# A change to a kernel

A Trainium2 kernel in raw Bass. Each change is traced through the code before it is run; then its result is given, and at the end why.

## The inputs

From the reference program:

~~~python
kernel_name = 'mk_gnn_ffn_d2_gnn_r16_2277e5'
~~~

The reference program's inputs, by name, type and shape:

~~~text
x: float32 [3125, 256]
src: int32 [100000]
dst: int32 [100000]
L0_gnn_W1: float32 [256, 256]
L0_gnn_a_src1: float32 [8, 32]
L0_gnn_a_dst1: float32 [8, 32]
L0_gnn_b1: float32 [256]
L0_gnn_W2: float32 [256, 256]
L0_gnn_a_src2: float32 [1, 256]
L0_gnn_a_dst2: float32 [1, 256]
L0_gnn_b2: float32 [256]
L0_ffn_gamma: float32 [256]
L0_ffn_beta: float32 [256]
L0_ffn_Wr: float32 [256, 8]
L0_ffn_br: float32 [8]
L0_ffn_W1: float32 [8, 256, 512]
L0_ffn_b1: float32 [8, 512]
L0_ffn_W2: float32 [8, 512, 256]
L0_ffn_b2: float32 [8, 256]
L1_gnn_Wq: float32 [256, 256]
L1_gnn_bq: float32 [256]
L1_gnn_Wk: float32 [256, 256]
L1_gnn_bk: float32 [256]
L1_gnn_Wv: float32 [256, 256]
L1_gnn_bv: float32 [256]
L1_gnn_Wp: float32 [256, 256]
L1_gnn_bp: float32 [256]
L1_gnn_ln_g: float32 [256]
L1_gnn_ln_b: float32 [256]
L1_gnn_W1: float32 [1024, 256]
L1_gnn_b1: float32 [1024]
L1_gnn_W2: float32 [256, 1024]
L1_gnn_b2: float32 [256]
L1_ffn_sW1: float32 [256, 256]
L1_ffn_sb1: float32 [256]
L1_ffn_sW2: float32 [256, 128]
L1_ffn_sb2: float32 [128]
L1_ffn_sW3: float32 [128, 256]
L1_ffn_sb3: float32 [256]
L1_ffn_eW1: float32 [4, 256, 128]
L1_ffn_eb1: float32 [4, 128]
L1_ffn_eW2: float32 [4, 128, 64]
L1_ffn_eb2: float32 [4, 64]
L1_ffn_eW3: float32 [4, 64, 256]
L1_ffn_eb3: float32 [4, 256]
L1_ffn_gW: float32 [256, 4]
L1_ffn_gb: float32 [4]
~~~

## The kernel

This version passes the check below. Parts that the changes do not touch are left out, as marked.

~~~python
from contextlib import ExitStack
import concourse.bass as bass
from concourse import mybir
P = 128
N = 3125
NT = -(-N // P)
NP = NT * P
LAST = N - (NT - 1) * P
F = 256
KF = F // P
HEADS = 8
E = 100000
EP = 125
EJ = E // EP
KEYS = 1024
# ... lines 16 to 24 stand in the diff
TN = TC * P
TH = TN // 2
NTC = NT // TC
AHEAD = max(CH, TN)
EPS = 1e-5
F32 = mybir.dt.float32
U32 = mybir.dt.uint32
BF16 = mybir.dt.bfloat16
ALU = mybir.AluOpType
ACT = mybir.ActivationFunctionType
AX = mybir.AxisListType
RMAX = bass.bass_isa.ReduceOp.max
class Chain:
    def __init__(self, eng, sem):
        self.eng, self.sem, self.n, self.base = eng, sem, 0, 0
    def __call__(self, ins):
        ins.then_inc(self.sem, 1)
        self.n += 1
        self.eng.wait_ge(self.sem, self.base + self.n)
class Core:
    def __init__(self, nc, ctx):
        self.nc, self.ctx, self.count, self.used = nc, ctx, 0, []
    def lasting_sem(self, name):
        self.count += 1
        return self.nc.alloc_semaphore(name=f"{name}_{self.count}")
    def sem(self, name):
        self.count += 1
        self.used.append(self.nc.alloc_semaphore(name=f"{name}_{self.count}"))
        return self.used[-1]
# ... lines 54 to 58 left out
    def sb(self, ctx, name, shape, dt=F32):
        self.count += 1
        return ctx.enter_context(self.nc.sbuf_tensor(f"{name}_{self.count}", shape, dt))
    def ps(self, ctx, name, shape, dt=F32):
        self.count += 1
        return ctx.enter_context(self.nc.psum_tensor(f"{name}_{self.count}", shape, dt))
def stage_load(core, x_in):
    nc = core.nc
    X, ident, onescol = core.X, core.ident, core.ones
    with ExitStack() as ctx:
        s_xpad, s_x, s_id = (core.sem(n) for n in ("x_pad_cleared", "x_in", "ident"))
        with nc.Block() as block:
# ... lines 71 to 77 left out
            def _(dve):
                nc.vector.memset(X[:, NT - 1, :], 0.0).then_inc(s_xpad, 1)
                nc.vector.memset(onescol[:, :], 1.0)
                nc.vector.memset(core.XT[:, :, NP:NP + AHEAD], 0.0)
            @block.gpsimd
            def _(pool):
                nc.gpsimd.memset(ident[:, :], 0.0).then_inc(s_id, 1)
                pool.wait_ge(s_id, 1)
                nc.gpsimd.affine_select(out=ident[:, :], in_=ident[:, :], compare_op=ALU.not_equal, fill=1.0,
                                        base=0, pattern=[[-1, P]], channel_multiplier=1).then_inc(s_id, 1)
# ... lines 88 to 99 stand in the diff
    nc, ident = core.nc, core.ident
    I32 = mybir.dt.int32
    TURNS = MERGES - ROW_BITS
    with ExitStack() as ctx:
        ids = core.sb(ctx, "edge_ids", [P, 2, EJ + NT], I32)
        part = core.sb(ctx, "parts", [P, 3, EJ + NT], I32)
        low = core.sb(ctx, "key_low", [P, EJ + NT])
        other = core.sb(ctx, "keys_other", [P, KEYS])
        row = core.sb(ctx, "row_number", [P, 4], I32)
        bit = core.sb(ctx, "row_bits", [P, TURNS + 1], I32)
        sign = core.sb(ctx, "row_signs", [P, TURNS + 1])
        flip = core.sb(ctx, "sign_diagonals", [P, TURNS, P])
        high = core.sb(ctx, "upper_keys", [P, 512])
        cols = core.ps(ctx, "by_column", [P, 2, 512])
        rows = core.ps(ctx, "by_row", [P, 2, 512])
        s_pad, s_ids, s_num, s_dve, s_sign, s_flip, s_cmp, s_cols, s_rows, s_high = (core.sem(n) for n in (
            "ids_padded", "ids_in", "numbers_made", "dve", "signs_made", "diagonals_made", "compared", "by_column", "by_row",
# ... lines 117 to 123 left out
        flat_cols = cols[:, :, :].rearrange("p b n -> p (b n)")
        with nc.Block() as block:
            @block.sync
            def _(sp):
                sp.wait_ge(s_pad, 2)
                for r, e in enumerate((src, dst)):
                    sp.dma_start(ids[0:EP, r, 0:EJ], e.rearrange("(p j) -> p j", p=EP)).then_inc(s_ids, 16)
                sp.wait_ge(s_ids, 32)
            @block.gpsimd
            def _(pool):
                nc.gpsimd.iota(row[:, 0:1], pattern=[[0, 1]], base=0, channel_multiplier=1).then_inc(s_num, 1)
                for r in range(2):
                    nc.gpsimd.iota(ids[:, r, EJ:EJ + NT], pattern=[[1, NT]], base=0, channel_multiplier=NT).then_inc(s_num, 1)
            @block.scalar
            def _(act):
                act.wait_ge(s_sign, 1)
                for q in range(TURNS):
                    nc.scalar.activation(flip[:, q, :], ident[:, :], ACT.Copy, scale=sign[:, q:q + 1]).then_inc(s_flip, 1)
                for q in range(TURNS):
                    for b in range(2):
                        act.wait_ge(s_cols, 2 * q + b + 1)
                        nc.scalar.copy(high[:, b * 256:(b + 1) * 256].rearrange("p (g m) -> p g m", m=1 << q),
                                       pairs(cols[:, b, :], 1 << q)[:, :, 1, :]).then_inc(s_high, 1)
                    act.wait_ge(s_rows, 2 * q + 1)
                    nc.scalar.copy(high[:, :], rows[:, 1, :]).then_inc(s_high, 1)
            @block.tensor
            def _(pe):
                pe.wait_ge(s_flip, TURNS)
                for k in range(ROW_BITS + 1, MERGES + 1):
                    a = keys if merged(k - 1) % 2 else other
                    pe.wait_ge(s_cmp, 2 * merged(k - 1))
                    for g in range(KEYS // P):
                        ins = nc.tensor.matmul(cols[:, g // 4, g % 4 * P:(g % 4 + 1) * P], a[:, g * P:(g + 1) * P],
# ... lines 157 to 160 left out
                    a = keys if n % 2 else other
                    pe.wait_ge(s_cmp, 2 * n)
                    for g in (4, 5, 6, 7, 0, 1, 2, 3):
                        ins = nc.tensor.transpose(rows[:, g // 4, g % 4 * P:(g % 4 + 1) * P], a[:, g * P:(g + 1) * P],
# ... lines 165 to 168 left out
            def _(dve):
                link = Chain(dve, s_dve)
                nc.vector.memset(ids[:, 0, 0:EJ], 0).then_inc(s_pad, 1)
                nc.vector.memset(ids[:, 1, 0:EJ], 4000).then_inc(s_pad, 1)
                dve.wait_ge(s_num, 3)
                link(nc.vector.tensor_scalar(row[:, 1:2], row[:, 0:1], 1, None, ALU.logical_shift_right))
                link(nc.vector.tensor_tensor(row[:, 2:3], row[:, 0:1], row[:, 1:2], ALU.bitwise_xor))
                for q in range(TURNS):
                    nc.vector.tensor_scalar(bit[:, q:q + 1], row[:, 2:3], q, 1, ALU.logical_shift_right, ALU.bitwise_and)
                link(nc.vector.tensor_scalar(bit[:, TURNS:TURNS + 1], row[:, 0:1], 1, None, ALU.bitwise_and))
# ... lines 179 to 192 stand in the diff
                n = 0
                for k in range(1, MERGES + 1):
                    q = k - ROW_BITS - 1
                    for j in range(q, -1, -1):
                        a, out, m = (keys, other, 1 << j) if n % 2 else (other, keys, 1 << j)
                        if j == q:
                            dve.wait_ge(s_cols, 2 * q + 2)
                            dve.wait_ge(s_high, 3 * q + 2)
                            compare(out, pairs(flat_cols, m)[:, :, 0, :], high[:, :].rearrange("p (g m) -> p g m", m=m), m)
# ... lines 202 to 205 left out
                    for j in range(min(k, ROW_BITS) - 1, -1, -1):
                        a, out, m = (keys, other, 1 << j) if n % 2 else (other, keys, 1 << j)
                        if q >= 0 and j == ROW_BITS - 1:
                            dve.wait_ge(s_rows, 2 * q + 2)
                            dve.wait_ge(s_high, 3 * q + 3)
                            compare(out, rows[:, 0:1, :], high[:, :].unsqueeze(1), m)
                        else:
                            dve.wait_ge(s_cmp, 2 * n)
                            hi = pairs(a[:, :], m)[:, :, 1, ::-1] if j == k - 1 else pairs(a[:, :], m)[:, :, 1, :]
                            compare(out, pairs(a[:, :], m)[:, :, 0, :], hi, m)
                        n += 1
                dve.wait_ge(s_cmp, 2 * n)
    core.stage_ends()
# ... lines 219 to 225 stand in the diff
        count16 = core.sb(ctx, "step_number_16", [P, STEPS], F16)
        ones16 = core.sb(ctx, "ones_16", [P, P], BF16)
        tile = core.sb(ctx, "tile_number", [P, G])
        lasti = core.sb(ctx, "last_key", [P, 2, G], I32)
        last = core.sb(ctx, "last_block", [P, 2, G])
        past = core.sb(ctx, "tile_is_past", [P, G, STEPS], BF16)
        ended = core.sb(ctx, "tile_ends_by", [P, G, NB], BF16)
        tnow = core.sb(ctx, "tile_of_step", [P, STEPS], F16)
        pick = core.sb(ctx, "step_takes_tile", [P, 4, STEPS])
# ... lines 235 to 243 stand in the diff
            @block.gpsimd
            def _(pool):
                nc.gpsimd.iota(count[:, :], pattern=[[1, STEPS]], base=0, channel_multiplier=0,
                               allow_small_or_imprecise_dtypes=True).then_inc(s_num, 1)
                nc.gpsimd.iota(tile[:, :], pattern=[[1, G]], base=0, channel_multiplier=G,
                               allow_small_or_imprecise_dtypes=True).then_inc(s_num, 1)
            @block.tensor
# ... lines 251 to 257 stand in the diff
                for g in range(G):
                    pe.wait_ge(s_ended, g + 1)
                    ins = nc.tensor.matmul(bps[:, 0:NB], ones16[:, :], ended[:, g, :], start=(g == 0), stop=(g == G - 1))
# ... lines 261 to 268 stand in the diff
            def _(dve):
                link = Chain(dve, s_dve)
                nc.vector.memset(ones16[:, :], 1.0)
# ... lines 272 to 278 stand in the diff
                    nc.vector.tensor_scalar(past[:, g, :], count16[:, :], last[:, 1, g:g + 1], None, ALU.is_gt).then_inc(s_past, 1)
                for g in range(G):
# ... lines 281 to 308 stand in the diff
                link(nc.vector.tensor_copy(s_of[:, :], cut[:, 1, :]))
    core.stage_ends()
def stage_counts(core, d_of, s_of, at_step, at_block):
    nc, C = core.nc, core.C
    F16, G = mybir.dt.float16, SET // TURN
# ... lines 314 to 401 stand in the diff
    core.stage_ends()
def stage_edges(core, src, dst):
    with ExitStack() as ctx:
        keys = core.sb(ctx, "keys", [P, KEYS])
# ... lines 406 to 412 stand in the diff
def stage_norm(core, src, dst, gamma=None, beta=None, times=1, park=None):
    nc, XT, ident = core.nc, core.XT, core.ident
    with ExitStack() as ctx:
        stats = core.sb(ctx, "stats", [P, NT, 6])
        mv = core.sb(ctx, "mean_and_variance", [P, NT, 2])
        std = core.sb(ctx, "std", [P, NT])
        gb = core.sb(ctx, "gamma_beta", [P, 2, KF])
        flip = core.ps(ctx, "flip", [P, 8, 512])
        s_gb, s_stats, s_dve, s_std, s_norm, s_flip, s_park = (core.sem(n) for n in (
            "gamma_in", "stats_made", "dve", "std_made", "tile_normed", "flipped", "parked"))
        s_evac = [core.sem("evacuated_by_vector"), core.sem("evacuated_by_scalar")]
        turns = [(k, t0, min(4, NT - t0)) for t0 in range(0, NT, 4) for k in range(KF)]
        def evacuate(eng, mine):
            if gamma is not None:
                eng.wait_ge(s_gb, 32)
            for n, (k, t0, m) in enumerate(turns):
# ... lines 429 to 431 left out
                out, bank = XT[:, k, t0 * P:(t0 + m) * P], flip[:, n % 8, 0:m * P]
                if gamma is None:
                    ins = nc.scalar.copy(out, bank) if mine else nc.vector.tensor_copy(out, bank)
                elif mine:
                    ins = nc.scalar.activation(out, bank, ACT.Identity, scale=gb[:, 0, k:k + 1], bias=gb[:, 1, k:k + 1])
                else:
                    ins = nc.vector.tensor_scalar(out, bank, gb[:, 0, k:k + 1], gb[:, 1, k:k + 1], ALU.mult, ALU.add)
                ins.then_inc(s_evac[mine], 1)
        with nc.Block() as block:
# ... lines 441 to 453 left out
            def _(dve):
                link = Chain(dve, s_dve)
                a = src
                for n in range(times):
# ... lines 458 to 465 left out
                    link(nc.vector.tensor_scalar(std[:, :], mv[:, :, 1], EPS, None, ALU.add))
                    dve.wait_ge(s_std, n + 1)
                    link(nc.vector.reciprocal(std[:, :], std[:, :]))
                    for t in range(NT):
                        nc.vector.tensor_scalar(dst[:, t, :], a[:, t, :], mv[:, t, 0:1], std[:, t:t + 1],
                                                ALU.subtract, ALU.mult).then_inc(s_norm, 1)
# ... lines 472 to 480 left out
            def _(pe):
                for n, (k, t0, m) in enumerate(turns):
# ... lines 483 to 490 left out
def stage_gat_weights(core, g, W, a_src, a_dst, H):
    nc, XT = core.nc, core.XT
    D = F // H
    R = g.rep
    wx, wdb, msg, kap, bias = g.wx, g.wdb, g.msg, g.kap, g.bias
    with ExitStack() as ctx:
# ... lines 497 to 506 left out
        proj = core.ps(ctx, "proj", [P, 8, 512])
        s_w, s_dve, s_wx, s_proj, s_h, s_pad, s_top, s_all, s_bias, s_exp = (core.sem(n) for n in (
            "w_in", "dve", "wx_made", "projected", "h_made", "pad_made", "top_made", "greatest_made", "bias_made", "exp_made"))
        with nc.Block() as block:
# ... lines 511 to 517 left out
            def _(pool):
                nc.gpsimd.memset(pad[:, :], 0.0).then_inc(s_pad, 1)
                pool.wait_ge(s_pad, 1)
                nc.gpsimd.affine_select(out=pad[:, :], in_=pad[:, :], compare_op=ALU.is_ge, fill=-1e30, base=N - 1,
                                        pattern=[[-P, NT]], channel_multiplier=-1).then_inc(s_pad, 1)
# ... lines 523 to 525 left out
            def _(dve):
# ... lines 527 to 531 left out
                nc.vector.tensor_copy(wdb[:, :, :, :], wd[:, :, :].unsqueeze(3).to_broadcast([P, KF, H, P])).then_inc(s_wx, 1)
# ... lines 533 to 539 left out
                nc.vector.tensor_scalar(bias[:, :], allm[:, :], -0.8, BIAS_K, ALU.mult, ALU.add).then_inc(s_bias, 1)
# ... lines 541 to 546 left out
            def _(act):
                for t in range(NT):
                    act.wait_ge(s_proj, t + 1)
                    nc.scalar.copy(h[:, t, :], proj[:, t % 8, 0:F + H]).then_inc(s_h, 1)
# ... lines 551 to 568 left out
def load_counts(core, sp, cbuf, s_c, s_used, per, start=0):
    nc, C = core.nc, core.C
    rows = C[0:CELLS, 0:1].rearrange("(l t p d) o -> l p t (d o)", t=ST, p=P, d=NP)
    def load(slot, part, cols):
        sp.dma_start(cbuf[:, slot, :, :], rows[part][:, :, cols]).then_inc(s_c[slot], 16)
# ... lines 574 to 583 left out
def wait_counts(eng, s_c, i, u, part):
    n = u * NL + part
    eng.wait_ge(s_c[n % 2], (i * NL + n // 2 + 1) * 16)
def stage_gat_aggregate(core, g, b, H):
# ... lines 588 to 598 left out
    with ExitStack() as ctx:
# ... lines 600 to 610 left out
        acc = core.ps(ctx, "acc", [P, 4, 512])
        row = core.ps(ctx, "row", [P, 4, 512])
        s_c = [core.sem("counts_in") for _ in range(2)]
        s_b, s_set, s_relu, s_mx, s_wo, s_row, s_exp, s_rho, s_w, s_used, s_free, s_den, s_div, s_act, s_ey, s_y = (
            core.sem(n) for n in (
# ... lines 616 to 626 left out
        def stack(m):
# ... lines 628 to 631 left out
            nc.scalar.copy(to[r:r + D, j // 4, :], sums[o:o + D, j // 2, :]).then_inc(s_den, 1)
        def divide(dve, m, c):
            if m == 0:
                dve.wait_ge(s_den, (c + 1) * (2 * H))
            if m < 4:
                part = den[:, m // 2, m % 2 * (CH // 2):(m % 2 + 1) * (CH // 2)]
                nc.vector.reciprocal(part, part).then_inc(s_div, 1)
            else:
                dve.wait_ge(s_div, c * 5 + 4)
                nc.vector.tensor_tensor(y[:, :, :], y[:, :, :], den[:, :, :], ALU.mult).then_inc(s_div, 1)
# ... lines 642 to 652 left out
        def add_parts(pool, c):
            pool.wait_ge(s_ey, c + 1)
            nc.gpsimd.tensor_tensor(core.XT_all[:, :, bass.ds(c * CH, CH)], y[:, :, :], ey[:, :, :], ALU.add).then_inc(s_y, 1)
        with nc.Block() as block:
# ... lines 657 to 661 left out
            def _(pe):
                nc.tensor.sem_inc(s_used, WR)
# ... lines 664 to 667 left out
                with pe.Fori(0, NCH // 2) as i:
                    for u in range(2):
                        c = 2 * i + u
                        for n in range(per):
# ... lines 672 to 675 left out
                            if t == 0 and j % 2 == 0:
                                pe.wait_ge(s_free, c * 4 + j // 2 + 1)
# ... lines 678 to 685 left out
            def _(act):
                nc.scalar.sem_inc(s_exp, 1)
                nc.scalar.sem_inc(s_free, 4)
# ... lines 689 to 693 left out
                with act.Fori(0, NCH // 2) as i:
                    for u in range(2):
# ... lines 696 to 698 left out
                        for t in range(NT):
# ... lines 700 to 707 left out
                            if t == STACK_AT:
                                act.wait_ge(s_free, c * 4 + 4)
# ... lines 710 to 719 left out
                        for q in range(4):
                            act.wait_ge(s_used, WR + c * per + (NT - 1) * H + 2 * q + 2)
                            nc.scalar.copy(sums[:, q, :], acc[:, q, 0:CH]).then_inc(s_free, 1)
                act.wait_ge(s_free, NCH * 4 + 4)
                act.wait_ge(s_y, NCH + 1)
# ... lines 725 to 728 left out
            def _(pool):
                nc.gpsimd.sem_inc(s_y, 1)
                nc.gpsimd.sem_inc(s_wo, 1)
                with pool.Fori(0, NCH // 2) as i:
                    for u in range(2):
                        c = 2 * i + u
                        for t in range(NT):
                            for q, j in enumerate(others):
# ... lines 737 to 741 left out
                                nc.gpsimd.tensor_tensor(w[:, n % WR, :], mx[:, m % MR, :], cbuf[:, (u * NL + t // ST) % 2, t % ST, :],
                                                        ALU.mult).then_inc(s_wo, 1)
# ... lines 744 to 746 left out
                pool.wait_ge(s_y, NCH + 2)
            @block.vector
            def _(dve):
                nc.vector.sem_inc(s_w, 1)
                nc.vector.memset(less[:, :], -1.0).then_inc(s_set, 1)
                nc.vector.memset(sums[:, :, :], 1.0).then_inc(s_set, 1)
                nc.vector.tensor_scalar(nkap[:, :, :], kap[:, :, :], -1.0, None, ALU.mult).then_inc(s_set, 1)
                dve.wait_ge(s_exp, H + 1)
                bound_rho(0)
                with dve.Fori(0, NCH // 2) as i:
                    for u in range(2):
                        c = 2 * i + u
                        dve.wait_ge(s_rho, c + 1)
                        for n in range(per):
# ... lines 761 to 768 left out
                            nc.vector.scalar_tensor_tensor(out=w[:, n % WR, :], in0=rho[:, u, j, :], scalar=kap[:, t, j:j + 1],
                                                           in1=cbuf[:, (u * NL + t // ST) % 2, t % ST, :],
                                                           op0=ALU.max, op1=ALU.mult).then_inc(s_w, 1)
# ... lines 772 to 775 left out
                dve.wait_ge(s_rho, NCH + 1)
# ... lines 777 to 786 left out
def stage_gat_one_head(core, g, b):
# ... lines 788 to 791 left out
    with ExitStack() as ctx:
# ... lines 793 to 800 left out
        acc = core.ps(ctx, "acc", [P, TC, 512])
        row = core.ps(ctx, "row", [P, 2, 512])
        s_c = [core.sem("counts_in") for _ in range(NL)]
        s_b, s_less, s_row, s_exp, s_rho, s_w, s_used, s_inv, s_raw, s_act, s_ey, s_elu, s_y = (core.sem(n) for n in (
# ... lines 805 to 816 left out
        with nc.Block() as block:
            @block.sync
            def _(sp):
                rows = core.C[0:CELLS, 0:1].rearrange("(l t p d) o -> l p t (d o)", t=ST, p=P, d=NP)
                sp.dma_start(brow[:, :], b.partition_broadcast(P)).then_inc(s_b, 16)
                for n in range(NL):
                    sp.dma_start(cbuf[:, n, :, :], rows[n][:, :, 0:TN]).then_inc(s_c[n], 16)
                with sp.Fori(1, NTC) as i:
                    for n in range(NL):
                        sp.wait_ge(s_used, i * NT - NT + ST * (n + 1))
                        sp.dma_start(cbuf[:, n, :, :], rows[n][:, :, bass.ds(i * TN, TN)]).then_inc(s_c[n], 16)
# ... lines 828 to 858 left out
            def _(pool):
                nc.gpsimd.sem_inc(s_y, 1)
                nc.gpsimd.memset(less[:, :], -1.0).then_inc(s_less, 1)
                with pool.Fori(0, NTC) as i:
                    pool.wait_ge(s_ey, i + 1)
                    nc.gpsimd.tensor_tensor(y[:, :, :], y[:, :, :], ey[:, :, :], ALU.add).then_inc(s_elu, 1)
                    pool.wait_ge(s_elu, i + 1)
                    nodes = X[:, bass.ds(i * TC, TC), :]
                    nc.gpsimd.tensor_tensor(nodes, nodes, y[:, :, :], ALU.add).then_inc(s_y, 1)
                pool.wait_ge(s_y, NTC + 1)
            @block.vector
            def _(dve):
                nc.vector.sem_inc(s_raw, 1)
# ... lines 872 to 874 left out
                with dve.Fori(0, NTC) as i:
                    dve.wait_ge(s_rho, i + 1)
                    for t in range(NT):
# ... lines 878 to 881 left out
                        nc.vector.scalar_tensor_tensor(out=w[:, t % WR, :], in0=rho[:, :, :].rearrange("p h d -> p (h d)"),
                                                       scalar=kap[:, t, 0:1], in1=cbuf[:, t // ST, t % ST, :],
                                                       op0=ALU.max, op1=ALU.mult).then_inc(s_w, 1)
# ... lines 885 to 888 left out
                    nc.vector.reciprocal(inv[:, :], acc[:, :, F]).then_inc(s_inv, 1)
# ... lines 890 to 896 left out
def stage_ones_off(core):
    nc, C = core.nc, core.C
    with ExitStack() as ctx:
        d = core.sb(ctx, "diagonal", [P, NT])
        s_in, s_sub, s_out = core.sem("diag_in"), core.sem("diag_less"), core.sem("diag_out")
        diag = bass.AP(C.tensor, 0, [[NP + 1, NP], [1, 1]]).rearrange("(p t) o -> p t o", p=P)
        with nc.Block() as block:
            @block.sync
            def _(sp):
                sp.dma_start(d[:, :].unsqueeze(2), diag, allow_slow_non_contiguous=True).then_inc(s_in, 16)
                sp.wait_ge(s_sub, 1)
                sp.dma_start(diag, d[:, :].unsqueeze(2), allow_slow_non_contiguous=True).then_inc(s_out, 16)
                sp.wait_ge(s_out, 16)
            @block.vector
            def _(dve):
                dve.wait_ge(s_in, 16)
                nc.vector.tensor_scalar(d[:, :], d[:, :], -1.0, None, ALU.add).then_inc(s_sub, 1)
# ... lines 914 to 916 left out
        ins = nc.vector.max(vals[:, t, :], L[:, t, :])
    link(ins)
    for t in range(NT):
        ins = nc.vector.max_index(ids[:, t, :], vals[:, t, :], L[:, t, :])
# ... lines 921 to 932 left out
def stage_route(core, Wr, br, b2, wf, E_, softmax_first):
    nc, XT, X, ident = core.nc, core.XT, core.X, core.ident
    EL = 8
    with ExitStack() as ctx:
# ... lines 937 to 941 left out
        ids = core.sb(ctx, "ids", [P, NT, 8], U32)
        idf = core.sb(ctx, "ids_f", [P, NT, 2])
        iota = core.sb(ctx, "iota", [P, E_])
        w = core.sb(ctx, "pair", [P, NT, 2])
        hot = core.sb(ctx, "hot", [P, 2, NT, E_])
# ... lines 947 to 950 left out
        s_w, s_lg, s_dve, s_pair, s_e, s_iota, s_wf, s_tp, s_wft, s_bias, s_add = (core.sem(n) for n in (
            "w_in", "logits_made", "dve", "pair_made", "exp_made", "iota", "wf_made", "flipped", "wft_made", "bias_made", "added"))
        with nc.Block() as block:
# ... lines 954 to 988 left out
            def _(dve):
# ... lines 990 to 1016 left out
                for t in range(NT):
                    dve.wait_ge(s_bias, t + 1)
                    nc.vector.tensor_tensor(X[:, t, :], X[:, t, :], tp[:, t % 7, 0:F], ALU.add).then_inc(s_add, 1)
# ... lines 1020 to 1023 left out
def stage_nets(core, nets, wf=None, out_bias=None):
    nc, XT, X = core.nc, core.XT, core.X
    with ExitStack() as ctx:
        tiles, nload = [], 0
# ... lines 1028 to 1037 left out
        width = max(-(-l[5] // P) for t in tiles for l in t[:-1])
# ... lines 1039 to 1045 left out
        s_w, s_up, s_act, s_down, s_y, s_dve, s_x = (core.sem(n) for n in (
# ... lines 1047 to 1055 left out
        with nc.Block() as block:
# ... lines 1057 to 1068 left out
            def _(pe):
                pe.wait_ge(s_w, 16 * nload)
                nc.tensor.sem_inc(s_down, 1)
                with pe.Fori(0, NTC) as i:
# ... lines 1073 to 1088 left out
                    def down_step(e):
                        wt, _, _, nk, kp, _ = tiles[e][-1]
                        pe.wait_ge(s_act, i * NU + last_of[(e, len(tiles[e]) - 2)] + 2)
# ... lines 1092 to 1110 left out
            def _(act):
                act.wait_ge(s_w, 16 * nload)
                nc.scalar.sem_inc(s_act, 1)
# ... lines 1114 to 1125 left out
            def _(dve):
                link = Chain(dve, s_dve)
                dve.wait_ge(s_w, 16 * nload)
                nc.vector.sem_inc(s_y, 1)
                nc.vector.sem_inc(s_x, 1)
# ... lines 1131 to 1155 left out
def stage_kv(core, a, ks, msg):
    nc, XT = core.nc, core.XT
    HD, H, R = 32, 8, 4
    with ExitStack() as ctx:
# ... lines 1160 to 1167 left out
        ps = core.ps(ctx, "proj", [P, 8, 512])
        s_w, s_w4, s_ps, s_whole, s_left, s_second, s_ks, s_v, s_one = (core.sem(n) for n in (
# ... lines 1170 to 1257 left out
def stage_attention(core, a, ks, msg):
    nc, XT = core.nc, core.XT
    D, H = 32, 8
# ... lines 1261 to 1276 left out
    sums, den, num = whole[:, 0:4, :], whole[:, 4:6, :], whole[:, 6:8, :]
    stack_at, recip_at = 1, 18
    with ExitStack() as ctx:
# ... lines 1280 to 1285 left out
        acc = core.ps(ctx, "acc", [P, 4, 512])
        sc = core.ps(ctx, "scores", [P, SR, 2, 512])
        s_c = [core.sem("counts_in") for _ in range(2)]
        s_b, s_ten, s_wq, s_w4, s_sc, s_read, s_ex, s_cl, s_w, s_used, s_free, s_y, s_div, s_left, s_second, s_q, s_den = (
# ... lines 1290 to 1320 left out
        def divide(dve, m, c):
# ... lines 1322 to 1325 left out
            if m < 4:
                part = den[:, m // 2, m % 2 * (CH // 2):(m % 2 + 1) * (CH // 2)]
# ... lines 1328 to 1482 left out
def stage_out_proj(core, a, T, parked):
    nc, XT, X = core.nc, core.XT, core.X
    with ExitStack() as ctx:
        w = core.sb(ctx, "w_p", [P, KF, F])
        bp = core.sb(ctx, "b_p", [P, F])
        ps = core.ps(ctx, "proj", [P, 8, 512])
# ... lines 1489 to 1534 left out
        stage_norm(core, core.X, T, park=parked)
    with ExitStack() as c:
        ks = core.sb(c, "k_stacks", [P, 8, NP], BF16)
        msg = core.sb(c, "values", [P, NT, 4, 96])
# ... lines 1539 to 1559 left out
def stage_store(core, out):
    nc, X = core.nc, core.X
    s_out = core.sem("stored")
# ... lines 1563 to 1569 left out
def program(nc, a, out):
    with ExitStack() as ctx:
        core = Core(nc, ctx)
        core.X = core.sb(ctx, "x", [P, NT, F])
        core.XT_all = core.sb(ctx, "xt", [P, KF, CH + NP + AHEAD])
        core.XT = core.XT_all[:, :, CH:CH + NP + AHEAD]
        core.ident = core.sb(ctx, "identity", [P, P])
        core.ones = core.sb(ctx, "ones", [P, P])
        core.C = nc.dram_tensor("edge_counts", (CELLS, 1), F32, kind="Internal").ap()
# ... lines 1579 to 1608 left out
~~~

## The check

Each version is built for the chip and then run in the instruction-level simulator with its race detector on. The run must end, and the outputs must be finite and agree with the reference within bounds. A version can fail by a data race, a semaphore race, a deadlock, NaN or inf, wrong values, a read of memory that it has not written, or a refusal by the build. The simulator fills memory that was never written with NaN and refuses most reads of bytes that still belong to an earlier tile.

## Change 1, to the kernel above

~~~diff
--- before.py
+++ after.py
@@ -16,9 +16,8 @@
 CELLS = NP * NP
 CH = 400
 NCH = NP // CH
-NB = NCH * NT
 PAD = 16384000
-STEPS = 1024
+STEPS = 1216
 ST = 5
 NL = NT // ST
 TC = 5
@@ -88,12 +87,18 @@
     core.stage_ends()
 MERGES = 17
 ROW_BITS = 10
+WIDE = 200
+NWIDE = NP // WIDE
+NB = NWIDE * NT
+SPAN = 32768
 SET = 16
 TURN = 4
-BANKS = 5
+GROUP = 5
+RING = 2 * GROUP
+DEPTH = 4
+RAN = DEPTH * SET
 ROW = 24
-IN_TABLE = "made on the chip from 807 tiles and 200 blocks, in 16 bits without a sign"
-GROUP = 5
+IN_TABLE = "made on the chip from 807 tiles and 400 blocks, in 16 bits without a sign"
 def merged(k):
     return k * (k + 1) // 2
 def stage_sort(core, src, dst, keys):
@@ -179,14 +184,14 @@
                 nc.vector.tensor_scalar(sign[:, :], bit[:, :], -2.0, 1.0, ALU.mult, ALU.add).then_inc(s_sign, 1)
                 nc.vector.memset(other[:, EJ + NT:KEYS], float(PAD))
                 dve.wait_ge(s_ids, 32)
-                link(nc.vector.tensor_scalar(part[:, 0, :], ids[:, 1, :], 2622, None, ALU.mult))
+                link(nc.vector.tensor_scalar(part[:, 0, :], ids[:, 1, :], 5243, None, ALU.mult))
                 link(nc.vector.tensor_scalar(part[:, 1, :], part[:, 0, :], 20, None, ALU.logical_shift_right))
                 link(nc.vector.tensor_scalar(part[:, 2, :], ids[:, 0, :], 7, None, ALU.logical_shift_right))
                 link(nc.vector.scalar_tensor_tensor(out=low[:, :], in0=ids[:, 1, :], scalar=float(P), in1=ids[:, 0, :],
                                                     op0=ALU.mult, op1=ALU.add))
-                link(nc.vector.scalar_tensor_tensor(out=low[:, :], in0=part[:, 2, :], scalar=float(65536 - P), in1=low[:, :],
+                link(nc.vector.scalar_tensor_tensor(out=low[:, :], in0=part[:, 2, :], scalar=float(SPAN - P), in1=low[:, :],
                                                     op0=ALU.mult, op1=ALU.add))
-                link(nc.vector.scalar_tensor_tensor(out=other[:, 0:EJ + NT], in0=part[:, 1, :], scalar=float(NT * 65536 - CH * P),
+                link(nc.vector.scalar_tensor_tensor(out=other[:, 0:EJ + NT], in0=part[:, 1, :], scalar=float(NT * SPAN - WIDE * P),
                                                     in1=low[:, :], op0=ALU.mult, op1=ALU.add))
                 dve.wait_ge(s_sign, 1)
                 link(nc.vector.tensor_scalar(other[:, :], other[:, :], sign[:, TURNS:TURNS + 1], None, ALU.mult))
@@ -219,7 +224,7 @@
 def stage_steps(core, keys, d_of, s_of, at_step, at_block):
     nc = core.nc
     G = KEYS // P
-    H = STEPS // 2
+    H = STEPS // 4
     I32, F16 = mybir.dt.int32, mybir.dt.float16
     with ExitStack() as ctx:
         count = core.sb(ctx, "step_number", [P, STEPS])
@@ -235,9 +240,8 @@
         block_of = core.sb(ctx, "block_of_step", [P, STEPS])
         rel = core.sb(ctx, "key_in_block", [P, STEPS], I32)
         cut = core.sb(ctx, "cut", [P, 2, STEPS], I32)
-        tps = core.ps(ctx, "tile_counts", [P, 2, 512])
+        tps = core.ps(ctx, "tile_counts", [P, 4, 512])
         bps = core.ps(ctx, "block_counts", [P, 512])
-        kps = core.ps(ctx, "step_keys", [P, 2, 512])
         s_num, s_dve, s_past, s_ended, s_tps, s_bps, s_pick, s_kps = (core.sem(n) for n in (
             "numbers_made", "dve", "past_made", "ended_made", "tiles_counted", "blocks_counted", "picks_made", "keys_picked"))
         with nc.Block() as block:
@@ -251,7 +255,7 @@
             def _(pe):
                 for g in range(G):
                     pe.wait_ge(s_past, g + 1)
-                    for h in range(2):
+                    for h in range(4):
                         ins = nc.tensor.matmul(tps[:, h, 0:H], ones16[:, :], past[:, g, h * H:(h + 1) * H],
                                                start=(g == 0), stop=(g == G - 1))
                 ins.then_inc(s_tps, 1)
@@ -261,8 +265,8 @@
                 ins.then_inc(s_bps, 1)
                 for g in range(G):
                     pe.wait_ge(s_pick, g + 1)
-                    for h in range(2):
-                        ins = nc.tensor.matmul(kps[:, h, 0:H], keys[:, g * P:(g + 1) * P], pick[:, g % 4, h * H:(h + 1) * H],
+                    for h in range(4):
+                        ins = nc.tensor.matmul(tps[:, h, 0:H], keys[:, g * P:(g + 1) * P], pick[:, g % 4, h * H:(h + 1) * H],
                                                start=(g == 0), stop=(g == G - 1))
                     ins.then_inc(s_kps, 1)
             @block.vector
@@ -272,7 +276,7 @@
                 link(nc.vector.tensor_copy(lasti[:, 0, :], keys[:, P - 1::P]))
                 dve.wait_ge(s_num, 2)
                 nc.vector.tensor_copy(count16[:, :], count[:, :])
-                link(nc.vector.tensor_scalar(lasti[:, 1, :], lasti[:, 0, :], 16, None, ALU.logical_shift_right))
+                link(nc.vector.tensor_scalar(lasti[:, 1, :], lasti[:, 0, :], 15, None, ALU.logical_shift_right))
                 link(nc.vector.tensor_copy(last[:, 0, :], lasti[:, 1, :]))
                 link(nc.vector.tensor_tensor(last[:, 1, :], last[:, 0, :], tile[:, :], ALU.add))
                 for g in range(G):
@@ -281,28 +285,34 @@
                     nc.vector.tensor_scalar(ended[:, g, :], count16[:, 0:NB], last[:, 0, g:g + 1], None, ALU.is_ge
                                             ).then_inc(s_ended, 1)
                 dve.wait_ge(s_tps, 1)
-                link(nc.vector.tensor_copy(tnow[:, :].rearrange("p (h n) -> p h n", h=2), tps[:, :, 0:H]))
+                link(nc.vector.tensor_copy(tnow[:, :].rearrange("p (h n) -> p h n", h=4), tps[:, :, 0:H]))
                 for g in range(G):
                     if g >= 4:
                         dve.wait_ge(s_kps, g - 3)
                     nc.vector.tensor_scalar(pick[:, g % 4, :], tnow[:, :], tile[:, g:g + 1], None, ALU.is_equal).then_inc(s_pick, 1)
                 link(nc.vector.tensor_tensor(block_of[:, :], count[:, :], tnow[:, :], ALU.subtract))
-                turns = block_of[0:1, :].rearrange("p (n g s) -> p n g s", g=SET // TURN, s=TURN)
-                nc.vector.tensor_scalar(at_step[:, :, SET:SET + SET // TURN], turns[:, :, :, TURN - 1], 1.0, float(NB + BANKS),
-                                        ALU.add, ALU.min)
-                link(nc.vector.tensor_scalar(cut[0:1, 0, :], block_of[0:1, :], 205.0, None, ALU.mult))
-                link(nc.vector.tensor_scalar(cut[0:1, 1, :], cut[0:1, 0, :], 10, None, ALU.logical_shift_right))
-                link(nc.vector.scalar_tensor_tensor(out=at_step[:, :, 0:SET], in0=cut[0:1, 1, :].rearrange("p (n s) -> p n s", s=SET),
-                                                    scalar=float(-BANKS), in1=block_of[0:1, :].rearrange("p (n s) -> p n s", s=SET),
-                                                    op0=ALU.mult, op1=ALU.add))
+                sets, turns = "p (n s) -> p n s", "p (n g s) -> p n g s"
+                for q, shift in ((0, 10), (1, 11)):
+                    link(nc.vector.tensor_scalar(cut[0:1, 0, :], block_of[0:1, :], 205.0, None, ALU.mult))
+                    link(nc.vector.tensor_scalar(cut[0:1, 1, :], cut[0:1, 0, :], shift, None, ALU.logical_shift_right))
+                    if q == 0:
+                        group = cut[0:1, 1, :].rearrange(turns, g=SET // TURN, s=TURN)[:, :, :, TURN - 1]
+                        link(nc.vector.tensor_scalar(at_step[:, :, SET:SET + SET // TURN], group, 1.0, None, ALU.add))
+                link(nc.vector.scalar_tensor_tensor(out=cut[0:1, 0, :], in0=cut[0:1, 1, :], scalar=float(-RING),
+                                                    in1=block_of[0:1, :], op0=ALU.mult, op1=ALU.add))
+                link(nc.vector.scalar_tensor_tensor(out=at_step[:, :, 0:SET], in0=cut[0:1, 0, :].rearrange(sets, s=SET),
+                                                    scalar=float(GROUP), in1=cut[0:1, 0, :].rearrange(sets, s=SET),
+                                                    op0=ALU.is_ge, op1=ALU.add))
                 dve.wait_ge(s_bps, 1)
-                nc.vector.scalar_tensor_tensor(out=at_block[:, :, 0:NT], in0=bps[0:1, 0:NB].rearrange("p (c t) -> p c t", t=NT),
-                                               scalar=float(2 * SET + 1), in1=count[0:1, 0:NB].rearrange("p (c t) -> p c t", t=NT),
-                                               op0=ALU.add, op1=ALU.add)
+                groups = "p (c l t) -> p c l t"
+                nc.vector.scalar_tensor_tensor(
+                    out=at_block[:, :, 0:NT // GROUP], in0=bps[0:1, 0:NB].rearrange(groups, t=GROUP, c=NWIDE)[:, :, :, GROUP - 1],
+                    scalar=float(RAN + 1), in1=count[0:1, 0:NB].rearrange(groups, t=GROUP, c=NWIDE)[:, :, :, GROUP - 1],
+                    op0=ALU.add, op1=ALU.add)
                 dve.wait_ge(s_kps, G)
                 link(nc.vector.scalar_tensor_tensor(
-                    out=rel[:, :].rearrange("p (h n) -> p h n", h=2), in0=block_of[:, :].rearrange("p (h n) -> p h n", h=2),
-                    scalar=-65536.0, in1=kps[:, :, 0:H], op0=ALU.mult, op1=ALU.add))
+                    out=rel[:, :].rearrange("p (h n) -> p h n", h=4), in0=block_of[:, :].rearrange("p (h n) -> p h n", h=4),
+                    scalar=float(-SPAN), in1=tps[:, :, 0:H], op0=ALU.mult, op1=ALU.add))
                 link(nc.vector.tensor_scalar(cut[:, 0, :], rel[:, :], 7, None, ALU.arith_shift_right))
                 link(nc.vector.tensor_scalar(cut[:, 1, :], rel[:, :], P - 1, None, ALU.bitwise_and))
                 link(nc.vector.tensor_scalar(d_of[:, :], cut[:, 0, :], 2000.0, -1.0, ALU.min, ALU.max))
@@ -314,88 +324,98 @@
     PER = NT // GROUP
     rows = C[0:CELLS, 0:1].rearrange("(l t p d) o -> l p t (d o)", t=GROUP, p=P, d=NP)
     with ExitStack() as ctx:
-        num = core.sb(ctx, "column_number", [P, CH])
-        num4 = core.sb(ctx, "column_number_fourfold", [P, CH, TURN], F16)
-        hot_s = core.sb(ctx, "src_one_hot", [P, 2, SET // TURN, P, TURN], BF16)
-        hot_d = core.sb(ctx, "dst_one_hot", [P, 2, SET // TURN, CH, TURN], BF16)
-        zero = core.sb(ctx, "zero", [P, CH])
-        zero16 = core.sb(ctx, "zero_16", [P, CH], BF16)
-        out = core.sb(ctx, "counts_out", [P, 2, GROUP, CH])
-        acc = core.ps(ctx, "acc", [P, BANKS, 512])
-        s_num, s_zero, s_hs, s_hd, s_step, s_free, s_copy, s_clr = (core.sem(n) for n in (
-            "numbers_made", "zero_made", "src_hot", "dst_hot", "step_added", "bank_free", "block_copied", "dve"))
+        num = core.sb(ctx, "column_number", [P, WIDE])
+        num4 = core.sb(ctx, "column_number_fourfold", [P, WIDE, TURN], F16)
+        hot_s = core.sb(ctx, "src_one_hot", [P, DEPTH, G, P, TURN], BF16)
+        hot_d = core.sb(ctx, "dst_one_hot", [P, DEPTH, G, WIDE, TURN], BF16)
+        zero = core.sb(ctx, "zero", [P, GROUP, WIDE])
+        zero16 = core.sb(ctx, "zero_16", [P, 512], BF16)
+        out = core.sb(ctx, "counts_out", [P, 2, GROUP, WIDE])
+        acc = core.ps(ctx, "acc", [P, RING + 2, 256])
+        s_num, s_zero, s_hs, s_hd, s_step, s_free, s_copy, s_four = (core.sem(n) for n in (
+            "numbers_made", "zero_made", "src_hot", "dst_hot", "step_added", "group_free", "group_copied", "fourfold_made"))
         s_out = [core.sem("group_stored") for _ in range(2)]
+        def bank_half(n, h):
+            _, values = nc.values_load_multi_w_load_instructions(
+                at_step[0:1, bass.ds(n, 1), h * 8:h * 8 + 8], engines=[mybir.EngineType.PE], min_val=0, max_val=RING,
+                skip_runtime_bounds_check_because=IN_TABLE)
+            return list(values)
+        def turns(n):
+            _, values = nc.values_load_multi_w_load_instructions(
+                at_step[0:1, bass.ds(n, 1), SET:SET + G], engines=[mybir.EngineType.PE], min_val=1, max_val=NB // GROUP + 2,
+                skip_runtime_bounds_check_because=IN_TABLE)
+            return list(values)
         with nc.Block() as block:
             @block.gpsimd
             def _(pool):
-                nc.gpsimd.iota(num[:, :], pattern=[[1, CH]], base=0, channel_multiplier=0,
+                nc.gpsimd.iota(num[:, :], pattern=[[1, WIDE]], base=0, channel_multiplier=0,
                                allow_small_or_imprecise_dtypes=True).then_inc(s_num, 1)
             @block.sync
             def _(sp):
                 for u in range(2):
                     nc.sync.sem_inc(s_out[u], 16)
-                def store(c, l, u, n):
-                    sp.wait_ge(s_copy, n)
-                    sp.dma_start(rows[l][:, :, bass.ds(c * CH, CH)], out[:, u, :, :]).then_inc(s_out[u], 16)
-                with sp.Fori(0, NCH // 2) as i:
+                with sp.Fori(0, NWIDE // 2) as i:
                     for m in range(2 * PER):
-                        store(2 * i + m // PER, m % PER, m % 2, i * (2 * NT) + (m + 1) * GROUP)
+                        sp.wait_ge(s_copy, i * (2 * PER) + m + 1)
+                        cols = bass.ds((2 * i + m // PER) * WIDE, WIDE)
+                        sp.dma_start(rows[m % PER][:, :, cols], out[:, m % 2, :, :]).then_inc(s_out[m % 2], 16)
                 for u in range(2):
-                    sp.wait_ge(s_out[u], NB // GROUP // 2 * 16 + 16)
+                    sp.wait_ge(s_out[u], NB // RING * 16 + 16)
             @block.scalar
             def _(act):
                 act.wait_ge(s_zero, 1)
-                with act.Fori(0, NCH // 2) as i:
+                with act.Fori(0, NWIDE // 2) as i:
                     for v in range(2):
-                        c = 2 * i + v
                         _, done = nc.values_load_multi_w_load_instructions(
-                            at_block[0:1, bass.ds(c, 1), 0:NT], engines=[mybir.EngineType.Activation], min_val=1, max_val=STEPS + 2 * SET,
-                            skip_runtime_bounds_check_because=IN_TABLE)
-                        for t in range(NT):
-                            m = v * PER + t // GROUP
-                            b = v * NT + t
-                            if t % GROUP == 0:
-                                act.wait_ge(s_out[m % 2], i * (PER * 16) + (m // 2 + 1) * 16)
-                            act.wait_ge(s_step, done[t])
-                            nc.scalar.copy(out[:, m % 2, t % GROUP, :], acc[:, t % BANKS, 0:CH]).then_inc(s_copy, 1)
-                            act.wait_ge(s_copy, i * (2 * NT) + b + 1)
-                            nc.scalar.copy(acc[:, t % BANKS, 0:CH], zero[:, :]).then_inc(s_free, 1)
+                            at_block[0:1, bass.ds(2 * i + v, 1), 0:PER], engines=[mybir.EngineType.Activation],
+                            min_val=1, max_val=STEPS + RAN, skip_runtime_bounds_check_because=IN_TABLE)
+                        for l in range(PER):
+                            m = v * PER + l
+                            group = acc[:, m % 2 * (GROUP + 1):m % 2 * (GROUP + 1) + GROUP, 0:WIDE]
+                            act.wait_ge(s_out[m % 2], i * (PER * 16) + (m // 2 + 1) * 16)
+                            act.wait_ge(s_step, done[l])
+                            nc.scalar.copy(out[:, m % 2, :, :], group).then_inc(s_copy, 1)
+                            act.wait_ge(s_copy, i * (2 * PER) + m + 1)
+                            nc.scalar.copy(group, zero[:, :, :]).then_inc(s_free, 1)
             @block.tensor
             def _(pe):
                 pe.wait_ge(s_zero, 2)
-                for b in range(BANKS):
-                    ins = nc.tensor.matmul(acc[:, b, 0:CH], zero16[:, 0:P], zero16[:, :], start=True, stop=True)
-                ins.then_inc(s_free, BANKS)
-                nc.tensor.sem_inc(s_step, 2 * SET)
-                with pe.Fori(0, STEPS // SET // 2) as i:
-                    for u in range(2):
-                        n = 2 * i + u
-                        _, bank = nc.values_load_multi_w_load_instructions(
-                            at_step[0:1, bass.ds(n, 1), 0:SET], engines=[mybir.EngineType.PE], min_val=0, max_val=BANKS - 1,
-                            skip_runtime_bounds_check_because=IN_TABLE)
-                        _, turn = nc.values_load_multi_w_load_instructions(
-                            at_step[0:1, bass.ds(n, 1), SET:SET + G], engines=[mybir.EngineType.PE], min_val=1, max_val=NB + BANKS,
-                            skip_runtime_bounds_check_because=IN_TABLE)
+                for b in range(RING // 2 + 1):
+                    ins = nc.tensor.matmul(acc[:, 2 * b:2 * b + 2, :], zero16[:, 0:P], zero16[:, :].rearrange("p (b n) -> p b n", b=2),
+                                           start=True, stop=True)
+                ins.then_inc(s_free, 2)
+                nc.tensor.sem_inc(s_step, RAN)
+                with pe.Fori(0, STEPS // RAN) as i:
+                    bank = bank_half(i * DEPTH, 0) + bank_half(i * DEPTH, 1)
+                    turn = turns(i * DEPTH)
+                    for u in range(DEPTH):
+                        n = i * DEPTH + u
                         pe.wait_ge(s_hs, n + 1)
                         pe.wait_ge(s_hd, n + 1)
+                        next_bank, next_turn = [], []
                         for m in range(SET):
                             g, s = m // TURN, m % TURN
                             if s == 0:
                                 pe.wait_ge(s_free, turn[g])
-                            nc.tensor.matmul(acc[:, bass.ds(bank[m], 1), 0:CH], hot_s[:, u, g, :, s], hot_d[:, u, g, :, s],
+                            nc.tensor.matmul(acc[:, bass.ds(bank[m], 1), 0:WIDE], hot_s[:, u, g, :, s], hot_d[:, u, g, :, s],
                                              start=False, stop=False, skip_group_check=True).then_inc(s_step, 1)
+                            if u + 1 < DEPTH and m in (4, 8):
+                                next_bank += bank_half(n + 1, m // 4 - 1)
+                            if u + 1 < DEPTH and m == 12:
+                                next_turn = turns(n + 1)
+                        bank, turn = next_bank, next_turn
             @block.vector
             def _(dve):
-                nc.vector.memset(zero[:, :], 0.0).then_inc(s_zero, 1)
+                nc.vector.memset(zero[:, :, :], 0.0).then_inc(s_zero, 1)
                 nc.vector.memset(zero16[:, :], 0.0).then_inc(s_zero, 1)
                 dve.wait_ge(s_num, 1)
-                nc.vector.tensor_copy(num4[:, :, :], num[:, :].unsqueeze(2).to_broadcast([P, CH, TURN])).then_inc(s_clr, 1)
-                dve.wait_ge(s_clr, 1)
-                with dve.Fori(0, STEPS // SET // 2) as i:
-                    for u in range(2):
-                        n = 2 * i + u
+                nc.vector.tensor_copy(num4[:, :, :], num[:, :].unsqueeze(2).to_broadcast([P, WIDE, TURN])).then_inc(s_four, 1)
+                dve.wait_ge(s_four, 1)
+                with dve.Fori(0, STEPS // RAN) as i:
+                    for u in range(DEPTH):
+                        n = i * DEPTH + u
                         dve.wait_ge(s_step, n * SET + SET)
-                        for hot, of, width, made in ((hot_s, s_of, P, s_hs), (hot_d, d_of, CH, s_hd)):
+                        for hot, of, width, made in ((hot_s, s_of, P, s_hs), (hot_d, d_of, WIDE, s_hd)):
                             value = of[:, bass.ds(n * SET, SET)].rearrange("p (g s) -> p g s", s=TURN).unsqueeze(2)
                             nc.vector.tensor_tensor(hot[:, u, :, :, :], num4[:, 0:width, :].unsqueeze(1).to_broadcast([P, G, width, TURN]),
                                                     value.to_broadcast([P, G, width, TURN]), ALU.is_equal).then_inc(made, 1)
@@ -406,7 +426,7 @@
         d_of = core.sb(ctx, "dst_of", [P, STEPS], mybir.dt.float16)
         s_of = core.sb(ctx, "src_of", [P, STEPS], mybir.dt.float16)
         at_step = core.sb(ctx, "block_at_step", [1, STEPS // SET, ROW], mybir.dt.uint16)
-        at_block = core.sb(ctx, "steps_at_block", [1, NCH, 32], mybir.dt.uint16)
+        at_block = core.sb(ctx, "steps_at_group", [1, NWIDE, 8], mybir.dt.uint16)
         stage_sort(core, src, dst, keys)
         stage_steps(core, keys, d_of, s_of, at_step, at_block)
         stage_counts(core, d_of, s_of, at_step, at_block)
~~~

### Trace

1. The diff in order.
- Constants: STEPS becomes 1216. New WIDE=200, NWIDE=16, NB=16·25=400, SPAN=32768, GROUP=5, RING=10, DEPTH=4, RAN=64. BANKS goes.
- `stage_sort`: key formula (5243, SPAN, WIDE).
- `stage_steps`: H=304, `tps` has 4 banks and replaces `kps`, shift 15, new `at_step` and `at_block` arithmetic.
- `stage_counts`: `acc` [P,12,256], four-deep one-hot buffers, ACT copies by group, semaphores s_step, s_free, s_copy and s_out, table loads split in halves.
- `stage_edges`: `at_block` [1,16,8].

2. Sort keys. Is `ids*5243 >> 20` equal to d//200, and exact in fp32? At d=199 the product is 1043357 < 1048576, giving 0. At d=3199 it is 16772357 < 2^24, and divided by 2^20 it gives 15. The pad value 4000 gives 20972000, above 2^24 but even, so representable, giving 20. The pad key is 20·(819200−25600)+512000 = 16384000, exactly PAD. A real key is block·32768 + (d%200)·128 + s%128; its low part is at most 25599 < 32768, and its largest value is under 400·32768 = 13107200. Ordering and exactness hold.

3. Is STEPS enough? Real keys are 100000+3200 = 103200, filling 806.25 tiles, so tiles 0..806. Blocks are 0..399. Step number is tile+block, at most 806+399 = 1205 < 1216. PAD>>15 is 500, so tile 806 ends at step 1306 and the trailing steps stay in it with block up to 1215−806 = 409. Integers up to 1215 are exact in fp16. 1216/16=76 sets and 1216/64=19 trips, both whole.

4. `tps` reuse. Could PE overwrite `tps` before DVE has read it? DVE runs `link(nc.vector.tensor_copy(tnow...tps[:, :, 0:H]))`, which waits for completion, and only then increments s_pick. PE waits `pe.wait_ge(s_pick, g + 1)` before the first matmul with start=True. The edge exists. Four regions of 304 columns each lie in their own bank, so a start flag clears only its own. DVE reads again after `s_kps` reaches 8. Banks: 4+1 of 8.

5. Table arithmetic. `205*b >> 10` is b//5 while b·0.000195 < 0.2, so through 409; `>> 11` is b//10 likewise through 409. The turn is b//5+1, at most 82, equal to `NB // GROUP + 2`. For b=7, cut is 7, and (7>=5)+7 = 8; for b=409 the remainder is 9 and the slot is 10, equal to max_val RING. Is `cut[0:1, 0, :]` overwritten while `group` is being read? `group` views row 1, and every write and read there is linked. The int32 operands stay small.

6. `at_block`. Its view splits 400 as c=16, l=5, t=5 and takes t=4, shape [1,16,5], matching `0:NT // GROUP`. For the last block of a group, the last step index is b+bps[b], so s_step must reach 64+b+bps[b]+1; `RAN + 1` plus count plus bps gives that. The largest is 64+1206 = 1270 ≤ 1280. One operand is PSUM, the other SBUF, which is legal.

7. Keys by step: rel = key − 32768·block. A key of a later block gives rel ≥ 32768−25599 at least from a differing block? Corrected: a later block adds a whole 32768 to a low part of 0 or more, so rel ≥ 32768 and rel>>7 ≥ 256, outside 0..199. An earlier block gives rel ≤ 25599−32768, negative, clamped to −1. Trailing steps on pads give 91·256 or more, clamped to 2000. No stray count arises.

8. PSUM layout. Slots are 1 KiB, two per bank. Even groups use slots 0–4 (banks 0,1,2), odd groups 6–10 (banks 3,4,5). Could ACT touch a bank while PE writes it? ACT reads `m % 2 * (GROUP + 1)` onward, five slots; i·10+m has parity m%2, matching the table. PE at that time writes the other parity's banks. The Trainium skill's PSUM page makes collision a matter of bank and quadrant, so the unused slot 5 keeps the halves apart. The opening matmuls with 512 columns and start=True set the bits in all six banks. The same page says ACT writes leave the bits alone, so later matmuls with start=False add onto ACT's zeros.

9. s_free. It starts at 2 from PE; group G waits for G+1, meaning groups 0..G−2 are freed. Group 0: 1; group 1: 2; group 2: 3, after group 0 is zeroed. Group 81: 82 = 2+80, reachable. Can a four-step turn deadlock by waiting for a group that the same turn must finish? Each block has at least one step, so a turn touches at most groups g and g+1. Waiting for g+1 needs g−1 freed, and g−1 ended before this turn because group g spans at least five steps. ACT's first increment follows matmuls that followed PE's increment.

10. One-hot ring. DVE for set n waits s_step ≥ 16n+16. Slot n%4 was used by set n−4, whose last matmul brings s_step to 64+16(n−3) = 16n+16. Exact for n=4 (80) and n=75 (1216). PE completes matmuls in program order according to the TensorE page, so the count names these steps. At n=0 the wait is 16 and `sem_inc(s_step, RAN)` gives 64.

11. Stores. ACT's wait on `s_out[m % 2]` is i·80+(m//2+1)·16: first trip 16 (preset); m=2 gives 32, one store done; last i=7, m=9 gives 640, or 39 stores plus preset. The final wait is 400//10·16+16 = 656, 40 stores plus preset. SP waits s_copy i·10+m+1, one increment per group, 80 in all. ACT zeros only after its own copy has completed. The row view has l=5, t=5, and columns end at 16·200=3200.

12. Table loads on PE. The halves are loaded after matmuls 4 and 8, and turns after 12; `bank` is complete before the next u. After m=12 roughly 3+16+4 values are live, close to the earlier 20 and ACT's earlier 25. Whether registers are reused by liveness is the builder's matter; total values per body rise to 80. Nothing printed shows a limit. `at_step` was finished in the previous stage.

13. Space and names. `hot_d` stays 25600 bytes, `hot_s` is 16384 instead of 8192, `out` falls to 8000 from 16000; totals are nearly equal. `zero` and `zero16` are fully written before ACT and PE pass s_zero 1 and 2. `num4` uses 0:128 and 0:200, all written. `acc` is 12 KiB, six banks.

14. Forecast. The riskiest new access is ACT's three-bank copy and clear beside PE's table-addressed accumulation; `pe.wait_ge(s_free, turn[g])` together with `act.wait_ge(s_step, done[l])` closes it, with the gap slot keeping banks apart. The remaining doubt is register use in the PE body. No fault was found, and a pass is expected.

Verdict before the run: it passes the check (chance of passing: 83 in 100).

### Result

The version passed the check. It also gave the right result on a Trainium2 chip.

## Why change 1 passed

A near version failed with a data race:

~~~text
PsumBankConflict: PSUM bank conflict (core 0): Activation READ(acc_105) and the earlier PE WRITE(acc_105) both use PSUM bank 2, partitions 0-31, and nothing orders them: the earlier instruction is PE instruction #337 and engine Activation is only synchronized with PE instructions through #336.
Prior Instruction I-2312 :  PE Matmult out=[dt.float32@acc_105_set:R[PE_tmp_2310][[2560, 128], [1, 200]]] in=[dt.bfloat16@dst_one_hot_101_set+8803:[[12800, 128], [4, 200]], dt.bfloat16@src_one_hot_100_set+5635:[[8192, 128], [4, 128]]] start_tensor_calc=False stop_tensor_calc=False tile_size=(128, 128) tile_position=(0, 0)  update:S[step_added_110]++1
[cut]
~~~

From that version to this one:

~~~diff
--- before.py
+++ after.py
@@ -299,7 +299,9 @@
                         group = cut[0:1, 1, :].rearrange(turns, g=SET // TURN, s=TURN)[:, :, :, TURN - 1]
                         link(nc.vector.tensor_scalar(at_step[:, :, SET:SET + SET // TURN], group, 1.0, None, ALU.add))
-                link(nc.vector.scalar_tensor_tensor(out=at_step[:, :, 0:SET], in0=cut[0:1, 1, :].rearrange(sets, s=SET),
-                                                    scalar=float(-RING), in1=block_of[0:1, :].rearrange(sets, s=SET),
-                                                    op0=ALU.mult, op1=ALU.add))
+                link(nc.vector.scalar_tensor_tensor(out=cut[0:1, 0, :], in0=cut[0:1, 1, :], scalar=float(-RING),
+                                                    in1=block_of[0:1, :], op0=ALU.mult, op1=ALU.add))
+                link(nc.vector.scalar_tensor_tensor(out=at_step[:, :, 0:SET], in0=cut[0:1, 0, :].rearrange(sets, s=SET),
+                                                    scalar=float(GROUP), in1=cut[0:1, 0, :].rearrange(sets, s=SET),
+                                                    op0=ALU.is_ge, op1=ALU.add))
                 dve.wait_ge(s_bps, 1)
                 groups = "p (c l t) -> p c l t"
@@ -330,5 +332,5 @@
         zero16 = core.sb(ctx, "zero_16", [P, 512], BF16)
         out = core.sb(ctx, "counts_out", [P, 2, GROUP, WIDE])
-        acc = core.ps(ctx, "acc", [P, RING, 256])
+        acc = core.ps(ctx, "acc", [P, RING + 2, 256])
         s_num, s_zero, s_hs, s_hd, s_step, s_free, s_copy, s_four = (core.sem(n) for n in (
             "numbers_made", "zero_made", "src_hot", "dst_hot", "step_added", "group_free", "group_copied", "fourfold_made"))
@@ -336,5 +338,5 @@
         def bank_half(n, h):
             _, values = nc.values_load_multi_w_load_instructions(
-                at_step[0:1, bass.ds(n, 1), h * 8:h * 8 + 8], engines=[mybir.EngineType.PE], min_val=0, max_val=RING - 1,
+                at_step[0:1, bass.ds(n, 1), h * 8:h * 8 + 8], engines=[mybir.EngineType.PE], min_val=0, max_val=RING,
                 skip_runtime_bounds_check_because=IN_TABLE)
             return list(values)
@@ -370,5 +372,5 @@
                         for l in range(PER):
                             m = v * PER + l
-                            group = acc[:, m % 2 * GROUP:(m % 2 + 1) * GROUP, 0:WIDE]
+                            group = acc[:, m % 2 * (GROUP + 1):m % 2 * (GROUP + 1) + GROUP, 0:WIDE]
                             act.wait_ge(s_out[m % 2], i * (PER * 16) + (m // 2 + 1) * 16)
                             act.wait_ge(s_step, done[l])
@@ -379,5 +381,5 @@
             def _(pe):
                 pe.wait_ge(s_zero, 2)
-                for b in range(RING // 2):
+                for b in range(RING // 2 + 1):
                     ins = nc.tensor.matmul(acc[:, 2 * b:2 * b + 2, :], zero16[:, 0:P], zero16[:, :].rearrange("p (b n) -> p b n", b=2),
                                            start=True, stop=True)
~~~

The easiest place to break was PSUM bank sharing between the two five-slot groups. A slot of `acc` is 256 fp32, 1 KiB, so two slots fill one 2 KiB bank. ACT copies and clears one group while PE may already accumulate the next; `pe.wait_ge(s_free, turn[g])` only keeps PE from a group whose slots are not yet cleared, so adjacent groups overlap in time by design.

The near version packed ten slots: even groups in slots 0–4, odd in 5–9. Slots 4 and 5 share bank 2. Its message names exactly that bank: an Activation READ of `acc_105` against PE instruction #337, with Activation synchronized only through #336. `act.wait_ge(s_step, done[l])` orders ACT behind the matmuls of its own group, not behind the next group's first one; that #337 is such a matmul is likely, since its slot comes from a register.

Here `acc` has `RING + 2` slots, and `op0=ALU.is_ge, op1=ALU.add` adds 1 to remainders 5–9, giving 6–10. ACT reads from `m % 2 * (GROUP + 1)`. Groups occupy banks 0–2 and 3–5. The rule, no two engines unordered on one bank and quadrant, is in the message and the Trainium skill's PSUM page.

The trace in hindsight. The forecast was right, and step 8 decided it: it counted 1 KiB slots, banks 0–2 against 3–5, and named the gap slot as what keeps the halves apart.

Step 1 lists GROUP=5 and NB among the new constants; the diff only moves GROUP and changes the value of NB. Nothing rests on that.

Step 5's bound holds: b·0.000195 is the excess over b/5, which stays under 0.2 while b < 1024, and so through 409. At b=409, 205·409 = 83845 gives 81, which is 409//5.

Step 7 says "differing block?" and corrects itself; the corrected figures hold.

Step 12 rested on unknown register handling by the builder; the pass settles that the build accepts these loads. Step 10's recount, 64+16(n−3) = 16n+16, holds.

To carry over. When a change packs several accumulators into one PSUM bank and lets one engine drain a group while PE fills the next, convert each group's slots to bank numbers and check that no bank holds slots of both groups.
